# A change to a kernel

A Trainium2 kernel in raw Bass. Each change is traced through the code before it is run; then its result is given, and at the end why.

## The inputs

From the reference program:

~~~python
kernel_name = 'mk_decoder_preln_d1_seqx_r4_4040d3'
~~~

The reference program's inputs, by name, type and shape:

~~~text
x: float32 [16, 128, 256]
ctx_1024: float32 [16, 128, 256]
L0_attn_w_q: float32 [256, 256]
L0_attn_w_k: float32 [256, 256]
L0_attn_w_v: float32 [256, 256]
L0_xattn_Wq: float32 [8, 128, 256]
L0_xattn_bq: float32 [8, 128]
L0_xattn_Wk: float32 [8, 128, 256]
L0_xattn_bk: float32 [8, 128]
L0_xattn_Wv: float32 [8, 128, 256]
L0_xattn_bv: float32 [8, 128]
L0_xattn_Wc: float32 [256, 1024]
L0_xattn_bc: float32 [256]
L0_ffn_rw1: float32 [256, 256]
L0_ffn_rb1: float32 [256]
L0_ffn_rw2: float32 [256, 8]
L0_ffn_rb2: float32 [8]
L0_ffn_ew1: float32 [8, 256, 512]
L0_ffn_eb1: float32 [8, 512]
L0_ffn_ew2: float32 [8, 512, 256]
L0_ffn_eb2: float32 [8, 256]
~~~

## The kernel

This version passes the check below. Parts that the changes do not touch are left out, as marked.

~~~python
from contextlib import ExitStack
import numpy as np
import concourse.bass as bass
from concourse import mybir
F32 = mybir.dt.float32
F16 = mybir.dt.float16
BF16 = mybir.dt.bfloat16
U32 = mybir.dt.uint32
I32 = mybir.dt.int32
ALU = mybir.AluOpType
ACT = mybir.ActivationFunctionType
AX = mybir.AxisListType.X
P = 128
B, L, D = 16, 128, 256
GB = 4
G = B // GB
# ... lines 17 to 21 left out
E, HID = 8, 512
MC = HID // P
# ... lines 24 to 26 left out
UP = 256.0
DOWN = 1.0 / (UP * UP)
MID = 16.0
MID_DOWN = 1.0 / (MID * UP)
# ... lines 31 to 34 left out
class Room:
    def __init__(self, ap):
        self.ap, self.at = ap, 0
    def take(self, a, b):
        view = self.ap[:, self.at:self.at + a * b].rearrange("p (a b) -> p a b", a=a)
        self.at += a * b
        assert self.at <= self.ap.shape[1]
        return view
    def cells(self, n, dt=F32):
        words = -(-n * (2 if dt is F16 else 4) // 4)
        view = self.ap[:, self.at:self.at + words]
        self.at += words
        assert self.at <= self.ap.shape[1]
        return view if dt is F32 else view.bitcast(dt)
    def grid(self, a, b, dt=F32):
        return self.cells(a * b, dt).rearrange("p (a b) -> p a b", a=a)
# ... lines 51 to 56 stand in the diff
CHOOSE, NEW_COUNTS, NEW_LANES = 3, 6, 8
FULL = -(-(OLD * L * 2 - E * (P - 1)) // P)
REST = (B * L * 2 - FULL * P + E * (P - 1)) // P
assert FULL + REST == TILES
WORDS_FULL = -(-FULL // STEPS)
WORDS = WORDS_FULL - (-REST // STEPS)
JO, JN = 2 * OLD, 2 * GB
FAR = 16384
SKIP = 8192
RW = ROW // 2
CONSTS = (("before", P), ("iota_p", P), ("iota_t", TILES), ("steps", B), ("less", E * E), ("token", B), ("iota8", E),
          ("ident", P), ("octal", STEPS))
def column(t):
    return t if t < FULL else t - FULL + WORDS_FULL * STEPS
def decoder(nc, a, out):
# ... lines 72 to 78 stand in the diff
    split = nc.dram_tensor("split", [P, PARTS, MC, 2, D], F16, kind="Internal").ap()
    with ExitStack() as ctx:
        def sb(name, shape, dt=F32):
            return ctx.enter_context(nc.sbuf_tensor(name, shape, dt))
        def bank(name):
            return ctx.enter_context(nc.psum_tensor(name, [P, 512], F32))
        def sem(name):
            return ctx.enter_context(nc.semaphore(name))
        eidx, dc, identh = sb("eidx", [P, B, 2]), sb("dc", [P, sum(n for _, n in CONSTS)]), sb("identh", [P, P], F16)
        up_f, up, down = (sb("up_f", [P, E, KC * HID]), sb("up", [P, E, MC, 2, D], F16), sb("down", [P, E, MC, 2, D], F16))
        row = sb("row", [P, GB, ROW], F16)
        ge, gs, g1, g2 = (sb(n, [P, GB]) for n in ("ge", "gs", "g1", "g2"))
        m1, m2 = sb("m1", [P, GB, E]), sb("m2", [P, GB, E])
        room, cols = Room(dc), {}
        for name, n in CONSTS:
            cols[name] = room.cells(n)
        before, iota_p, iota_t, steps, less, token, iota8, ident, octal = (cols[k] for k, _ in CONSTS)
        room = Room(up_f[:].rearrange("p e n -> p (e n)").bitcast(F16))
        w2h, w2l = room.take(KC, 3072), room.take(KC, 3072)
        w1h, w1l = room.take(KC, 768), room.take(KC, 768)
        r1h, r1l = sb("r1h", [P, KC, D], F16), sb("r1l", [P, KC, D], F16)
        wch, wcl = sb("wch", [P, H, D], F16), sb("wcl", [P, H, D], F16)
        rw2s = sb("rw2s", [P, KC, E])
        rb1s, rb1half = sb("rb1s", [P, KC]), sb("rb1half", [P, KC])
        rb2s = sb("rb2s", [P, E])
        bias = sb("bias", [P, 3 * H])
        bcs = sb("bcs", [P, D])
        cst = sb("cst", [P, 2 * P + 5 * P])
        cosT = cst[:, 0:P]
        sinT = cst[:, P:2 * P]
        masks = sb("masks", [P, 5, P], BF16)
        identb = sb("identb", [P, P], BF16)
        still = sb("still", [P, TOK], F16)
        nhalf = sb("nhalf", [P, GB])
        room = Room(up[:, 0:E // 2].rearrange("p e m k d -> p (e m k d)").bitcast(F32))
        cg = room.take(KC, TOK)
        qr, kr, v1 = room.take(KC, TOK), room.take(KC, TOK), room.take(GB, D)
        xn = sb("xn", [P, GB, D])
        room = Room(up[:, E // 2:E].rearrange("p e m k d -> p (e m k d)"))
        xTh, xTl, cTh, cTl = (room.take(KC, TOK) for _ in range(4))
        nh, nl = (room.take(GB, D) for _ in range(2))
        stats, mv = sb("stats", [P, GB, 6]), sb("mv", [P, GB, 2])
        veps, rstd, rstd_up = sb("veps", [P, GB]), sb("rstd", [P, GB]), sb("rstd_up", [P, GB])
        rope = sb("rope", [P, 4, TOK])
        small = sb("small", [P, 2 * GB * P + GB * D])
        room = Room(small)
        p1, pT1, xg = room.take(GB, P), room.take(GB, P), room.take(GB, D)
        mx1, nm1, sum1, inv1 = (sb(n, [P, GB]) for n in ("mx1", "nm1", "sum1", "inv1"))
# ... lines 127 to 133 stand in the diff
        oTh, oTl = (room.cells(2 * H * P, F16).rearrange("p (s h t) -> p s h t", s=2, h=H) for _ in range(2))
        x1, x2 = room.take(GB, D), room.take(GB, D)
        rTh, rTl = sb("rTh", [P, KC, TOK], F16), sb("rTl", [P, KC, TOK], F16)
        xb, th = rope[:, 0:2, :], rope[:, 2:4, :]
        lg, mx8 = sb("lg", [P, GB, E]), sb("mx8", [P, GB, E])
        ix8 = sb("ix8", [P, GB, E], U32)
        gd = sb("gd", [P, GB])
        ixf = sb("ixf", [P, GB, 2])
        raws, halved = sb("raws", [P, 2 * MC * D]), sb("halved", [P, 2 * MC * 2 * D], F16)
        raw = [raws[:, k * MC * D:(k + 1) * MC * D].rearrange("p (m d) -> p m d", m=MC) for k in range(2)]
        halves = [halved[:, k * MC * 2 * D:(k + 1) * MC * 2 * D].rearrange("p (m k d) -> p m k d", m=MC, k=2)
# ... lines 145 to 156 left out
        tpA_full, tpA_free = sem("tpA_full"), sem("tpA_free")
        tpB_full, tpB_free = sem("tpB_full"), sem("tpB_free")
        pj_full, pj_free = (sem("pj0_full"), sem("pj1_full")), (sem("pj0_free"), sem("pj1_free"))
        sc_full, sc_free = (sem("sc0_full"), sem("sc1_full")), (sem("sc0_free"), sem("sc1_free"))
        ov_full, ov_free = sem("ov_full"), sem("ov_free")
        op_full, op_free = sem("op_full"), sem("op_free")
        TPA, TPB, PJ, SC, OV, OP = 7, 6, 18, (8, 6), 2, 6
        PROJ = 14
        HALVES = (slice(0, GB // 2), slice(GB // 2, GB))
        const_in, w1_in, wk_in, wv_in, wq_in = (sem(n) for n in ("const_in", "w1_in", "wk_in", "wv_in", "wq_in"))
        wc_in, r_in, xg_in, cg_in, table_in, bc_in = (
            sem(n) for n in ("wc_in", "r_in", "xg_in", "cg_in", "table_in", "bc_in"))
        ready, nhalf_set = sem("ready"), sem("nhalf_set")
        last_tanh, last_hid = sem("last_tanh"), sem("last_hid")
        w1_hi, w1_lo, w2_hi, w2_lo, r1_hi, r1_lo = (
            sem(n) for n in ("w1_hi", "w1_lo", "w2_hi", "w2_lo", "r1_hi", "r1_lo"))
        ln = {k: {s: sem(f"ln{k}_{s}") for s in ("stats", "aggr", "var", "pow", "rstd", "xn", "hi", "lo")}
              for k in (1, 2, 3)}
        c_hi, c_lo = sem("c_hi"), sem("c_lo")
        rope_add = sem("rope_add")
        max1, neg1, inv1_done, x1_bias = (
            sem(n) for n in ("max1", "neg1", "inv1_done", "x1_bias"))
        neg2, inv2_done, norm2 = (sem(n) for n in ("neg2", "inv2_done", "norm2"))
        base_done, r_tanh, r_hid = (sem(n) for n in ("base_done", "r_tanh", "r_hid"))
        top8, top8i, gdiff, gexp, gsum, gate1, gate2, ixf_done, hot, wrow, wrow2 = (
            sem(n) for n in ("top8", "top8i", "gdiff", "gexp", "gsum", "gate1", "gate2", "ixf_done", "hot", "wrow",
                             "wrow2"))
        still_set = sem("still_set")
        wc_hi, wc_lo, bv_full, bc_done, o_hi = (sem(n) for n in ("wc_hi", "wc_lo", "bv_full", "bc_done", "o_hi"))
        kept, waited = sem("kept"), sem("waited")
        raw_in, halves_out = [sem(f"raw_in{k}") for k in range(2)], [sem(f"halves_out{k}") for k in range(2)]
        part_hi, part_lo = sem("part_hi"), sem("part_lo")
# ... lines 189 to 192 left out
        row_out, base_out, up_hi, up_lo = (sem(n) for n in ("row_out", "base_out", "up_hi", "up_lo"))
        up_in, split_up_in, split_in = sem("up_in"), sem("split_up_in"), sem("split_in")
        spare_in, spare_hi, spare_lo = [sem(f"spare_in{q}") for q in range(3)], sem("spare_hi"), sem("spare_lo")
        room = Room(small)
        hot_old, hot_new = room.cells(2 * OLD * E), room.cells(2 * GB * E)
        both = room.grid(B, E, F16)
# ... lines 199 to 201 left out
        slot, sloti, ti, ri = room.cells(JO + JN), room.cells(JO + JN, I32), room.cells(JO + JN, I32), room.cells(JO + JN, I32)
        tf, rf = room.cells(JO + JN, F16), room.cells(JO + JN)
        sign, signed = room.cells(B), room.cells(JO + JN)
        inv, mag, size, isneg, iszero, dsum = (room.cells(REST) for _ in range(6))
        texp, digits = room.cells(WORDS * STEPS), room.grid(WORDS, STEPS)
        packed = room.cells(WORDS)
        below = room.grid(REST, E)
        pay = room.cells((JO + JN) * REST, F16)
        (count, full_n, full_first, quota, used, used_s, first_s, open_, off_o, off_n, rest_n, rest_first, last_t, shift_o,
         shift_n, left, left_n) = (room.cells(E) for _ in range(17))
        sooner, sooner_n = room.grid(G, TILES // SLOTS), room.cells(G)
# ... lines 213 to 220 stand in the diff
        got = [room.cells(RW, U32) for _ in range(SLOTS)]
        room = Room(up_f[:, E // 2:E].rearrange("p e n -> p (e n)"))
        hT = [room.grid(MC, P) for _ in range(SLOTS)]
        hTh = [room.grid(MC, P, F16) for _ in range(SLOTS)]
        hTl = [room.grid(MC, P, F16) for _ in range(SLOTS)]
# ... lines 226 to 231 stand in the diff
        beforeh, onesh, iotah = (sb(n, [P, P], F16) for n in ("beforeh", "onesh", "iotah"))
        gate = [sb(f"gate{s}", [P, 1]) for s in range(STEPS)]
        src_row, dst_row = sb("src_row", [P, TILES], U32), sb("dst_row", [P, TILES], U32)
        texp_i, packed_i = sb("texp_i", [P, WORDS * STEPS], I32), sb("packed_i", [P, WORDS], I32)
        early_i, euler = sb("early_i", [P, G], I32), sb("euler", [P, GB])
        tp, hb, yb = sc0, (pj0, pj1, op), (sc1, tpA, tpB)
# ... lines 238 to 244 stand in the diff
        gathered = [sem(f"gathered{s}") for s in range(SLOTS)]
# ... lines 246 to 252 stand in the diff
        picked_t = picked.rearrange("(k g p b) d -> k g p b d", k=2, b=GB, g=G)
        out_t = out.rearrange("b p d -> (b p) d").rearrange("(g p b) d -> g p b d", b=GB, g=G)
        block = ctx.enter_context(nc.Block())
        @block.sync
        def _(sp):
            sp.sem_inc(row_out, 16)
# ... lines 259 to 267 left out
            sp.dma_start(bcs[:], bcd.rearrange("(a n) -> a n", a=1).broadcast_to([P, D])).then_inc(bc_in, 16)
# ... lines 269 to 272 left out
            sp.dma_start(rb2s[:], rb2.rearrange("(a n) -> a n", a=1).broadcast_to([P, E])).then_inc(r_in, 16)
# ... lines 274 to 313 left out
                    spare_raw(2, part_lo, PARTS)
                sp.wait_ge(wrow2, r + 1)
                sp.dma_start(rows_t[r], row[:].bitcast(U32)).then_inc(row_out, 16)
            sp.wait_ge(pj_full[0], PJ * (G - 1) + PROJ)
            sp.wait_ge(pj_full[1], PJ * (G - 1) + PROJ)
            sp.dma_start(up_f[:, 0, :], late[:, 0, :]).then_inc(up_in, 16)
            for k in range(2):
# ... lines 321 to 336 stand in the diff
            sp.dma_start(resid.rearrange("p (g b) d -> p g b d", b=GB),
                         base.rearrange("(g p b) d -> p g b d", b=GB, g=G)).then_inc(resid_in, 16)
            sp.wait_ge(early_done, 1)
            def scattered_for(k):
                n = sp.value_load(early_i[0:1, k:k + 1], min_val=16, max_val=16 * (TILES // SLOTS))
                for s in range(SLOTS):
                    sp.wait_ge(scattered[s], n)
# ... lines 344 to 354 left out
        def _(pool):
# ... lines 356 to 362 left out
            def front(g, r=None):
                for i, dst in enumerate((qr, kr)):
                    pool.wait_ge(pj_free[0], PJ * g + i + 1)
                    pool.wait_ge(pj_free[1], PJ * g + i + 1)
                    if r is not None:
                        pool.wait_ge(max1, g)
                    pool.tensor_tensor(dst[:, 0, :], rope[:, 0, :], rope[:, 2, :], ALU.add)
                    pool.tensor_tensor(dst[:, 1, :], rope[:, 3, :], rope[:, 1, :], ALU.subtract)\
                        .then_inc(rope_add, 1)
                    if i == 0 and r is not None:
                        power(3, r)
                power(2, g)
                if r is None:
# ... lines 376 to 379 left out
            def back(g, more):
                for n in range(8):
                    if n == 0 and more:
                        power(1, g + 1)
                    if n >= 2:
                        pool.wait_ge((tpA_full, tpB_full)[n % 2],
                                     (TPA * g + 3, TPB * g + 2)[n % 2] + (n - 2) // 2 + 1)
                    pool.wait_ge(inv2_done, 8 * g + n + 1)
                    for k in (slice(0, 2), slice(2, 4)):
                        pool.tensor_tensor(pn2[:, n % 2, k], p2[:, n % 2, k],
# ... lines 390 to 398 left out
            def gather(t):
                s = t % SLOTS
                if t >= SLOTS:
                    pool.wait_ge(tp_free, t - SLOTS + 1)
                    pool.wait_ge(gated, t - SLOTS + 1)
                known = B if t >= FULL else OLD
                pool.indirect_dma_start(got[s], None, rows[0:known * L],
                                        bass.IndirectOffsetOnAxis(src_row[:, t:t + 1], 0),
                                        bounds_check=known * L - 1, oob_is_err=False).then_inc(gathered[s], 16)
            def scatter(t):
# ... lines 409 to 413 left out
                if t + LAG + 1 < TILES:
                    pool.wait_ge(h_lo, t + LAG + 1)
                pool.wait_ge(y_free, t + 2)
                pool.indirect_dma_start(picked, bass.IndirectOffsetOnAxis(dst_row[:, t:t + 1], 0), ys[s], None,
# ... lines 418 to 443 left out
        def _(act):
            copy = lambda out, in_, scale=1.0: act.activation(out, in_, ACT.Copy, scale=scale)
            def high(k, n, dst, bs=slice(0, GB)):
                act.wait_ge(ln[k]["xn"], n + 1)
                copy(dst, xn[:, bs]).then_inc(ln[k]["hi"], 1)
            def early(g, part):
                if part == 0:
                    act.wait_ge(cg_in, 16 * (g + 1))
                    copy(cTh[:], cg[:], UP).then_inc(c_hi, 1)
                else:
                    act.wait_ge(tpA_full, TPA * (g - 1) + 3)
                    high(1, g, nh[:])
            def turned(g):
                act.wait_ge(tpA_full, TPA * g + 1)
                copy(xTh[:], tpA[:].bitcast(F16)).then_inc(tpA_free, 1)
            def project(g, kind, js):
                for j in js:
# ... lines 461 to 464 left out
                    if kind == 1:
                        h0 = 512 * (j % 2)
                        copy(v2[:, j // 2, h0:h0 + 512], pj[s][:], DOWN).then_inc(pj_free[s], 1)
# ... lines 468 to 482 left out
            def part_high(r, k):
# ... lines 484 to 486 left out
                copy(halves[c][:, :, 0, :], raw[c][:], UP).then_inc(part_hi, 1)
            def weights_high(i, q, src):
                act.wait_ge(q, 16)
                copy(w2h[:, :, 1024 * i:1024 * i + 1024], src, UP).then_inc(w2_hi, 1)
            def front(g, r=None, final=False):
                if r is not None:
                    part_high(r, 1)
                for i, (bank_, full, free, use) in enumerate(((ov, ov_full, ov_free, OV * g), (op, op_full, op_free, OP * g))):
                    act.wait_ge(full, use + 1)
                    copy(v1[:, 2 * i:2 * i + 2, :], bank_[:], DOWN).then_inc(free, 1)
                if r is None:
                    weights_high(1, wv_in, wvf)
                project(g, 0, range(2))
                if r is not None:
# ... lines 501 to 503 left out
                if r is None:
# ... lines 505 to 511 left out
                act.wait_ge(tpA_full, TPA * g + 2)
                copy(pT1[:], tpA[:]).then_inc(tpA_free, 1)
                if r is not None:
                    act.wait_ge(sc_full[0], SC[0] * r + 7)
                    copy(rTh[:], sc0[:].bitcast(F16)).then_inc(sc_free[0], 1)
                project(g, 1, range(1))
                if r is not None:
# ... lines 519 to 523 left out
                if r is not None:
                    act.wait_ge(rope_add, 2 * g + 2)
                    router(r, SC[0] * r + 6, SC[1] * r + 4)
                else:
                    act.wait_ge(r_in, 64)
                    copy(r1h[:], r1f, UP).then_inc(r1_hi, 1)
                    copy(rb1half[:], rb1s[:], 0.5).then_inc(r1_hi, 1)
                    project(g, 1, range(4, 6))
                high(2, g, nh[:])
                project(g, 1, range(4 if r is not None else 6, 8))
                act.wait_ge(tpA_full, TPA * g + 3)
                copy(xTh[:], tpA[:].bitcast(F16)).then_inc(tpA_free, 1)
                if final:
                    spare_high(1)
                if r is None:
                    act.wait_ge(wc_in, 16)
                    copy(wch[:], wcf, UP).then_inc(wc_hi, 1)
                project(g, 2, range(1))
                if r is not None:
                    gate_exp(r)
            def up_high():
                act.wait_ge(up_in, 16)
                copy(up[:, E // 2, :, 0, :], up_f[:, 0, :].rearrange("p (m d) -> p m d", m=MC), UP).then_inc(up_hi, 1)
            def spare_high(q):
# ... lines 548 to 550 left out
                if q == 2:
                    act.wait_ge(tpB_full, TPB * (G - 1) + 2)
                copy(up[:, SPARE[q], :, 0, :], spare[q].rearrange("p (m d) -> p m d", m=MC), UP).then_inc(spare_hi, 1)
            def back(g, more):
# ... lines 555 to 558 left out
                for n in range(8 + 4):
                    if n >= 4:
# ... lines 561 to 565 left out
                        copy(oTh[:, (m // 2) % 2, hh:hh + 4, :].rearrange("p a b -> p (a b)"), pj[m % 2][:], MID)\
                            .then_inc(o_hi, 1)
                    if more and n == 8:
                        early(g + 1, 0)
                    if more and n == 11:
                        part_high(g, 0)
                        turned(g + 1)
                    if not more and n == 6:
                        up_high()
# ... lines 575 to 582 stand in the diff
                    if n >= 2:
                        act.wait_ge(norm2, 16 * g + 2 * n - 2)
                    act.wait_ge(neg2, 8 * g + n + 1)
                    for i in range(4):
                        last = act.activation(p2[:, s, i, :], sc[s][:, i * P:(i + 1) * P], ACT.Exp,
                                              bias=nm2[:, s, i:i + 1], scale=1.0,
# ... lines 589 to 593 left out
            copy(w1h, w1f, UP).then_inc(w1_hi, 1)
            high(1, 0, nh[:])
            act.wait_ge(cg_in, 16)
            copy(cTh[:], cg[:], UP).then_inc(c_hi, 1)
# ... lines 598 to 609 left out
            def last_turned(h):
                act.wait_ge(tpA_full, TPA * G + h + 1)
                t = slice(h * 2 * P, (h + 1) * 2 * P)
                copy(rTh[:, :, t], tpA[:].bitcast(F16).rearrange("p (c t) -> p c t", c=KC)[:, :, t]).then_inc(tpA_free, 1)
# ... lines 614 to 619 left out
            def take(t):
                act.wait_ge(tp_full, t + 1)
                copy(xt[t % SLOTS][:].rearrange("p a b -> p (a b)"), tp[:].bitcast(F16)[:, 0:4 * P]).then_inc(tp_free, 1)
            def silu(t):
# ... lines 624 to 628 left out
                e = act.value_load(texp_i[0:1, bass.ds(column(t), 1)], min_val=0, max_val=E - 1)
                act.wait_ge(h_full, t + 1)
                for m in range(MC):
                    last = act.activation(hT[s][:, m, :], hb[s][:, m * P:(m + 1) * P], ACT.Silu,
                                          bias=b1[:, bass.ds(e * MC + m, 1)], scale=DOWN)
                last.then_inc(silu_done, 1)
                act.wait_ge(silu_done, t + 1)
                if t >= SLOTS:
                    act.wait_ge(y_full, t - SLOTS + 1)
                act.activation(hTh[s][:], hT[s][:], ACT.Copy, scale=MID).then_inc(h_hi, 1)
# ... lines 639 to 662 left out
        def _(dve):
# ... lines 664 to 674 left out
            def normed(k, n, src, bs=slice(0, GB)):
                dve.wait_ge(ln[k]["pow"], n + 1)
                dve.tensor_scalar(rstd_up[:, bs], rstd[:, bs], UP, None, ALU.mult).then_inc(ln[k]["rstd"], 1)
                dve.wait_ge(ln[k]["rstd"], n + 1)
                for b in range(bs.start, bs.stop):
                    last = dve.tensor_scalar(xn[:, b, :], src[:, b, :], mv[:, b, 0:1], rstd_up[:, b:b + 1],
                                             ALU.subtract, ALU.mult)
                last.then_inc(ln[k]["xn"], 1)
            def low(k, n, hi, dst, bs=slice(0, GB)):
                dve.wait_ge(ln[k]["xn"], n + 1)
                dve.wait_ge(ln[k]["hi"], n + 1)
                dve.tensor_tensor(dst, xn[:, bs], hi, ALU.subtract).then_inc(ln[k]["lo"], 1)
            def context_low(g):
                dve.wait_ge(c_hi, g + 1)
                dve.scalar_tensor_tensor(out=cTl[:], in0=cg[:], scalar=UP, in1=cTh[:], op0=ALU.mult,
                                         op1=ALU.subtract).then_inc(c_lo, 1)
            def early(g, part):
# ... lines 692 to 698 left out
                else:
                    dve.wait_ge(tpB_full, TPB * (g - 1) + 2)
                    low(1, g, nh[:], nl[:])
            def turned(g):
                dve.wait_ge(tpB_full, TPB * g + 1)
                dve.tensor_copy(xTl[:], tpB[:].bitcast(F16)).then_inc(tpB_free, 1)
            def weights_low2(i, src):
                dve.wait_ge(w2_hi, i + 1)
                dve.scalar_tensor_tensor(out=w2l[:, :, 1024 * i:1024 * i + 1024], in0=src, scalar=UP,
                                         in1=w2h[:, :, 1024 * i:1024 * i + 1024], op0=ALU.mult,
                                         op1=ALU.subtract).then_inc(w2_lo, 1)
            def part_low(r, k):
                dve.wait_ge(part_hi, 4 * r + k + 1)
                dve.scalar_tensor_tensor(out=halves[k % 2][:, :, 1, :], in0=raw[k % 2][:], scalar=UP,
                                         in1=halves[k % 2][:, :, 0, :], op0=ALU.mult, op1=ALU.subtract).then_inc(part_lo, 1)
            def weights_low():
                dve.wait_ge(up_hi, 1)
                dve.scalar_tensor_tensor(out=up[:, E // 2, :, 1, :], in0=up_f[:, 0, :].rearrange("p (m d) -> p m d", m=MC),
                                         scalar=UP, in1=up[:, E // 2, :, 0, :], op0=ALU.mult,
                                         op1=ALU.subtract).then_inc(up_lo, 1)
            def spare_low(q):
                dve.wait_ge(spare_hi, q + 1)
                dve.scalar_tensor_tensor(out=up[:, SPARE[q], :, 1, :], in0=spare[q].rearrange("p (m d) -> p m d", m=MC),
                                         scalar=UP, in1=up[:, SPARE[q], :, 0, :], op0=ALU.mult,
                                         op1=ALU.subtract).then_inc(spare_lo, 1)
            def base_half(h):
                bs = HALVES[h]
                dve.wait_ge(ln[3]["xn"], G + h)
                dve.scalar_tensor_tensor(out=x2[:, bs], in0=xn[:, bs], scalar=1.0 / UP, in1=x2[:, bs], op0=ALU.mult,
# ... lines 728 to 731 left out
            def last_turned(h):
                dve.wait_ge(tpB_full, TPB * G + h + 1)
                t = slice(h * 2 * P, (h + 1) * 2 * P)
                dve.tensor_copy(rTl[:, :, t], tpB[:].bitcast(F16).rearrange("p (c t) -> p c t", c=KC)[:, :, t])\
# ... lines 736 to 745 left out
            def rows_low(r):
                normed(3, r, x2)
                dve.wait_ge(ln[3]["xn"], r + 1)
                dve.scalar_tensor_tensor(out=x2[:], in0=xn[:], scalar=1.0 / UP, in1=x2[:], op0=ALU.mult,
                                         op1=ALU.add).then_inc(base_done, 1)
                low(3, r, row[:, :, 0:D], row[:, :, D:2 * D])
            def router_turned(r, u1):
                dve.wait_ge(sc_full[1], u1 + 1)
                dve.tensor_copy(rTl[:], sc1[:].bitcast(F16)).then_inc(sc_free[1], 1)
# ... lines 755 to 762 left out
            def choose(r, bank_, full, free, use):
# ... lines 764 to 777 left out
                dve.tensor_tensor(gd[:], mx8[:, :, 1], mx8[:, :, 0], ALU.subtract).then_inc(gdiff, 1)
# ... lines 779 to 782 left out
                dve.tensor_copy(eidx[:, bass.ds(r * GB, GB), :], ixf[:]).then_inc(kept, 1)
# ... lines 784 to 800 left out
            def front(g, r=None, final=False):
# ... lines 802 to 859 left out
                dve.wait_ge(tpB_full, TPB * g + 2)
                dve.tensor_copy(xTl[:], tpB[:].bitcast(F16)).then_inc(tpB_free, 1)
                if r is None:
                    dve.wait_ge(r1_hi, 1)
                    dve.scalar_tensor_tensor(out=r1l[:], in0=r1f, scalar=UP, in1=r1h[:], op0=ALU.mult,
                                             op1=ALU.subtract).then_inc(r1_lo, 1)
# ... lines 866 to 869 left out
                    dve.scalar_tensor_tensor(out=wcl[:], in0=wcf, scalar=UP, in1=wch[:], op0=ALU.mult,
                                             op1=ALU.subtract).then_inc(wc_lo, 1)
# ... lines 872 to 875 left out
            def done(ins):
                step[0] += 1
                ins.then_inc(chain, 1)
# ... lines 879 to 902 left out
            def slots_of(hot_k, place, first_j, n):
                at = 2 * E * (first_j // 2)
                flat = placed[:, at:at + 2 * n * E]
# ... lines 906 to 909 left out
            def tile_experts(first, tiles, count_, at):
# ... lines 911 to 915 left out
                done(dve.tensor_reduce(texp[:, at:at + count_], below[:, 0:count_, :], AX, ALU.add))
                settled()
                done(dve.tensor_scalar(texp[:, at:at + count_], texp[:, at:at + count_], float(E - 1), None, ALU.min))
            def pack(w0, w1):
                settled()
                c = slice(w0 * STEPS, w1 * STEPS)
                dve.tensor_copy(texp_i[:, c], texp[:, c]).then_inc(texp_done, 1)
                done(dve.tensor_tensor(digits[:, w0:w1, :], texp[:, c].rearrange("p (i s) -> p i s", s=STEPS),
                                       octal.unsqueeze(1).to_broadcast([P, w1 - w0, STEPS]), ALU.mult))
# ... lines 925 to 931 left out
            def constants():
                dve.tensor_copy(beforeh[:], before)
# ... lines 934 to 955 left out
            def old_places():
# ... lines 957 to 972 left out
                dve.tensor_tensor(open_, count, used_s, ALU.subtract)
# ... lines 974 to 992 left out
            def sources(use, n, at):
# ... lines 994 to 999 left out
                dve.tensor_scalar(src_row[:, at:at + n], mag[:, 0:n], -1.0, 0.0, ALU.add, ALU.max).then_inc(idx_done, 1)
            def targets(n, at):
# ... lines 1002 to 1007 left out
                dve.tensor_tensor(dst_row[:, at:at + n], dsum[:, 0:n], iszero[:, 0:n], ALU.add).then_inc(dst_done, 1)
# ... lines 1009 to 1058 left out
            def hidden_low(t):
                s = t % SLOTS
                dve.wait_ge(h_hi, t + 1)
                dve.scalar_tensor_tensor(out=hTl[s][:], in0=hT[s][:], scalar=MID, in1=hTh[s][:], op0=ALU.mult,
                                         op1=ALU.subtract).then_inc(h_lo, 1)
            def take(t):
                s = t % SLOTS
                if t in (0, FULL):
                    dve.wait_ge(texp_done, (0, FULL).index(t) + 1)
                e = dve.value_load(texp_i[0:1, bass.ds(column(t), 1)], min_val=0, max_val=E - 1)
                dve.wait_ge(gathered[s], 16 * (t // SLOTS + 1))
                if t >= STEPS:
# ... lines 1071 to 1083 stand in the diff
                    dve.wait_ge(sc_free[s], (SC[0] * g + 1, SC[1] * g)[s] + n // 2 + 1)
                    if n >= 2:
                        dve.wait_ge(norm2, 16 * g + 2 * n - 2)
                    dve.reciprocal(inv2[:, s, :], sum2[:, s, :]).then_inc(inv2_done, 1)
                def transposed(m):
                    full, free, src = ((tpA_full, tpA_free, tpA), (tpB_full, tpB_free, tpB))[m % 2]
                    dve.wait_ge(full, ((TPA * g + 3), (TPB * g + 2))[m % 2] + m // 2 + 1)
                    if m >= 2:
                        dve.wait_ge(pj_full[m % 2], PJ * g + PROJ + m // 2)
                    dve.tensor_copy(pT2[:, m % 2].rearrange("p a b -> p (a b)"), src[:]).then_inc(free, 1)
                def outputs_low(m):
                    hh = 4 * (m % 2)
                    dve.wait_ge(o_hi, 8 * g + m + 1)
                    dve.scalar_tensor_tensor(out=oTl[:, (m // 2) % 2, hh:hh + 4, :].rearrange("p a b -> p (a b)"),
                                             in0=pj[m % 2][:], scalar=MID,
                                             in1=oTh[:, (m // 2) % 2, hh:hh + 4, :].rearrange("p a b -> p (a b)"),
                                             op0=ALU.mult, op1=ALU.subtract).then_inc(pj_free[m % 2], 1)
# ... lines 1101 to 1160 left out
                if not more:
# ... lines 1162 to 1171 left out
                    dve.wait_ge(op_free, OP * g + 2 + 2)
                    norm(3, G - 1, x2, HALVES[0])
                    residual(2, op)
                    pack(0, WORDS_FULL)
                    weights_low()
                    normed(3, G - 1, x2, HALVES[0])
# ... lines 1178 to 1186 stand in the diff
            dve.wait_ge(const_in, 16)
            dve.tensor_copy(identh[:], ident).then_inc(ready, 1)
            normed(1, 0, xg)
            dve.wait_ge(w1_hi, 1)
            dve.scalar_tensor_tensor(out=w1l[:], in0=w1f, scalar=UP, in1=w1h[:], op0=ALU.mult,
                                     op1=ALU.subtract).then_inc(w1_lo, 1)
# ... lines 1193 to 1205 left out
            dve.sem_inc(y_free, 1)
# ... lines 1207 to 1210 left out
            for t in range(TILES + LAG):
                if t + 2 < TILES:
                    take(t + 2)
                if t >= LAG:
                    weigh_out(t - LAG)
# ... lines 1216 to 1240 left out
                if t == NEW_LANES + 2:
                    tile_experts(rest_first, left_n, REST, WORDS_FULL * STEPS)
# ... lines 1243 to 1264 left out
        def _(pe):
            def transposes(bankA, bankB, hi, lo, fullA, fullB, lows, n):
                for dst, src, full in ((bankA, hi, fullA), (bankB, lo, fullB)):
                    if full is fullB:
                        pe.wait_ge(lows, n)
                    view = dst[:].bitcast(F16)
# ... lines 1271 to 1280 left out
            def turn_tokens(g, after=True):
                pe.wait_ge(ln[1]["hi"], g + 1)
                if after:
                    pe.wait_ge(tpA_free, TPA * g)
                    pe.wait_ge(tpB_free, TPB * g)
                transposes(tpA, tpB, lambda b, c: nh[:, b, c * P:(c + 1) * P],
                           lambda b, c: nl[:, b, c * P:(c + 1) * P], tpA_full, tpB_full, ln[1]["lo"], g + 1)
# ... lines 1288 to 1326 left out
            def front(g, r=None):
                pe.wait_ge(tpA_free, TPA * g + 1)
                pe.wait_ge(tpB_free, TPB * g + 1)
                for i in range(4):
                    if r is not None or i >= 2:
# ... lines 1332 to 1335 left out
                for i, (bank_, full, free, use) in enumerate(first):
                    if r is not None:
# ... lines 1338 to 1343 left out
                if r is None:
# ... lines 1345 to 1350 left out
                if r is None:
# ... lines 1352 to 1354 left out
                pe.matmul(sc0[:], identb[:], masks[:, 0:1, :].to_broadcast([P, 4, P]), start=True, stop=True,
                          skip_group_check=True)
                for b in range(GB):
                    s = slice(b * P, (b + 1) * P)
                    for c in range(KC):
                        last = pe.matmul(sc0[:, s], qr[:, c, s], kr[:, c, s], start=False,
                                         stop=(c == KC - 1), skip_group_check=True)
                last.then_inc(sc_full[0], 1)
                project(g, 0, range(4, 8))
                if r is not None:
# ... lines 1365 to 1369 left out
                last.then_inc(tpA_full, 1)
# ... lines 1371 to 1374 left out
                pe.wait_ge(tpA_free, TPA * g + 2)
# ... lines 1376 to 1396 left out
            def ranks(bs, use_counted, free):
# ... lines 1398 to 1400 left out
                pe.matmul(ov[:, 0:n_all * E], beforeh[:], both[:, bs].rearrange("p b e -> p (b e)"), start=True, stop=True,
                          skip_group_check=True)
                for b in range(n_all):
                    n = n_all - b
                    ins = pe.matmul(ov[:, (b + 1) * E:(n_all + 1) * E].rearrange("p (n e) -> p n e", n=n), onesh[:],
                                    both[:, bs.start + b:bs.start + b + 1, :].to_broadcast([P, n, E]), start=False, stop=True,
                                    skip_group_check=True)
                ins.then_inc(ov_full, 1)
            def table(entries, tiles, paid, lanes, free):
# ... lines 1410 to 1412 left out
                for j in range(entries):
                    ins = pe.matmul(ov[:, 0:tiles], hot_r[:, j, :], pay[:, j * tiles:(j + 1) * tiles],
                                    start=(j == 0), stop=(j == entries - 1))
                ins.then_inc(ov_full, 1)
            def turn(t):
# ... lines 1418 to 1420 left out
                g = got[s].bitcast(F16)
                v = tp[:].bitcast(F16)
                for j in range(4):
                    ins = pe.transpose(v[:, j * P:(j + 1) * P], g[:, j * P:(j + 1) * P], identh[:])
                ins.then_inc(tp_full, 1)
            def back(g, more):
                pe.wait_ge(tpA_free, TPA * g + 3)
                pe.wait_ge(tpB_free, TPB * g + 2)
                project(g, 2, range(5))
                def turn_quad(m):
                    dst, full, free, use = ((tpA, tpA_full, tpA_free, TPA * g + 3),
                                            (tpB, tpB_full, tpB_free, TPB * g + 2))[m % 2]
                    pe.wait_ge(free, use + m // 2)
                    for i in range(4):
                        if i % 2 == 0:
                            pe.wait_ge(norm2, 16 * g + 2 * m + i // 2 + 1)
                        last = pe.transpose(dst[:, i * P:(i + 1) * P], pn2[:, m % 2, i, :], ident)
                    last.then_inc(full, 1)
                def scores(n):
# ... lines 1440 to 1445 left out
                    pe.matmul(sc[s][:], identb[:],
                              masks[:, 1 + 2 * (n % 2):3 + 2 * (n % 2), :].unsqueeze(2).to_broadcast([P, 2, 2, P]),
                              start=True, stop=True, skip_group_check=True)
                    if n == 0:
                        pe.wait_ge(pj_free[1], PJ * g + 12)
                    for i in range(4):
                        if n == 1:
                            pe.wait_ge(pj_free[i % 2], PJ * g + PROJ - 1 + i // 2)
                        last = pe.matmul(sc[s][:, i * P:(i + 1) * P], qT[:, h0 + i, t], kT[:, h0 + i, t],
                                         start=False, stop=True, skip_group_check=True)
                    last.then_inc(sc_full[s], 1)
                for n in range(8 + 4):
# ... lines 1458 to 1467 left out
                    if n == 2 or 4 <= n < 11:
                        m = max(n - 3, 0)
                        b, h0 = m // 2, 4 * (m % 2)
                        free, use = ((tpA_free, TPA * g + 3), (tpB_free, TPB * g + 2))[m % 2]
                        pe.wait_ge(free, use + m // 2 + 1)
                        pe.wait_ge(pj_free[m % 2], PJ * g + PROJ + m // 2)
                        for i in range(4):
                            h = h0 + i
                            last = pe.matmul(pj[m % 2][:, i * P:(i + 1) * P], v2[:, b, h * DH:(h + 1) * DH],
                                             pT2[:, m % 2, i, :], start=True, stop=True)
# ... lines 1478 to 1501 left out
            def keep_warm(bank_, count):
                for _ in range(count):
                    pe.matmul(bank_[:], still[:, 0:P], still[:], start=True, stop=True, skip_group_check=True)
# ... lines 1505 to 1518 left out
            def last_rows(h):
                pe.wait_ge(ln[3]["hi"], G + h)
                pe.wait_ge(tpA_free, TPA * G + h)
                pe.wait_ge(tpB_free, TPB * G + h)
                for dst, at, full in ((tpA, 0, tpA_full), (tpB, D, tpB_full)):
                    if at == D:
                        pe.wait_ge(ln[3]["lo"], G + h)
                    view = dst[:].bitcast(F16)
                    for c in range(KC):
                        for b in range(HALVES[h].start, HALVES[h].stop):
                            last = pe.transpose(view[:, c * TOK + b * P:c * TOK + (b + 1) * P],
                                                row[:, b, at + c * P:at + (c + 1) * P], identh[:])
                    last.then_inc(full, 1)
            def last_hidden(h):
                t = slice(h * 2 * P, (h + 1) * 2 * P)
                pe.wait_ge(tpA_free, TPA * G + h + 1)
                pe.wait_ge(tpB_free, TPB * G + h + 1)
# ... lines 1536 to 1549 left out
            down_rows = down[:].rearrange("p e m k d -> p (e m k d)")
# ... lines 1551 to 1554 left out
            def experts():
                w = pe.snap(next_turn, min_val=0, max_val=E ** STEPS - 1)
                return [(w >> (3 * k)) & (E - 1) for k in range(STEPS)]
            def step(t, e, before):
                s, q = t % SLOTS, (t - LAG) % SLOTS
                if t < 1 or t == TILES - 1:
                    pe.wait_ge(tp_free, t + 1)
                for m in range(MC):
                    j = 0
                    for c in range(KC) if e is not None else ():
                        for w, x in ((0, c), (0, KC + c), (1, c)):
                            at = e * (2 * MC * D) + ((c * HID + m * P) // D * 2 + w) * D + m * P % D
                            ins = pe.matmul(hb[s][:, m * P:(m + 1) * P], up_rows[:, bass.ds(at, P)], xt[s][:, x, :],
                                            start=(j == 0), stop=(j == 3 * KC - 1))
                            j += 1
                    if m == MC - 1 and e is not None:
                        ins.then_inc(h_full, 1)
                    if before is None:
                        continue
                    if m == 0:
# ... lines 1575 to 1585 stand in the diff
            pe.wait_ge(packed_done, 1)
            load(0)
            before, own = None, experts()
            last_rows(0)
            pe.wait_ge(up_lo, 1)
            pe.wait_ge(spare_lo, 3)
            pe.wait_ge(split_up_in, 16)
            for t in range(TILES + LAG):
                k = column(t) % STEPS
                if k == 0 and 0 < t < TILES:
                    before, own = own, experts()
                if t == LAG:
# ... lines 1598 to 1604 stand in the diff
                if k == LOAD_AT and column(t) // STEPS + 1 < WORDS and t < TILES:
                    if column(t) // STEPS + 1 == WORDS_FULL:
                        pe.wait_ge(packed_done, 2)
                    load(column(t) // STEPS + 1)
                if t + 2 < TILES:
                    turn(t + 2)
# ... lines 1611 to 1621 left out
                    table(JO + JN, REST, 2, JO // 8 + 1, RANK_NEW)
def extra_data(np, n, data):
    f = np.float32
    p = np.arange(P)
    row = lambda v: np.tile(np.asarray(v, f), (P, 1))
    up_w = n["L0_ffn_ew1"].reshape(E, KC, P, HID).transpose(2, 0, 1, 3).reshape(P, E, KC * HID)
    down_w = n["L0_ffn_ew2"].reshape(E, MC, P, D).transpose(2, 0, 1, 3).reshape(P, E, MC * D)
# ... lines 1629 to 1637 stand in the diff
        (P * np.arange(B)[None, :] + p[:, None] + 1).astype(f), row(np.arange(E)), np.eye(P, dtype=f),
        row(float(E) ** np.arange(STEPS))], axis=1)
def build(nc, a, out):
    decoder(nc, a, out)
def shape_constants(np):
    f = np.float32
    i = np.arange(D // 2, dtype=f)
    theta = np.power(f(10000.0), (f(-2.0) * (i - f(1.0)) / f(D)).astype(f)).astype(f)
    ang = (np.arange(L, dtype=f)[:, None] * theta[None, :]).astype(f)
    q = np.arange(L)[:, None]
    k = np.arange(L)[None, :]
    masks = [np.where(k <= q, 0.0, NEG)]
    for d in (1, 2, 4, 8):
        off = k - q
        ok = (off % d == 0) & (off // d >= -((WIN - 1) // 2)) & (off // d <= WIN - 1 - (WIN - 1) // 2)
        masks.append(np.where(ok, 0.0, NEG))
    return np.concatenate([np.cos(ang).T, np.sin(ang).T] + masks, axis=1).astype(f)
def kernel(**inputs):
    import numpy as np
    import concourse.bacc as bacc
    from concourse.bass_utils import run_bass_kernel_spmd
    def chunks(a):
        return a.reshape(KC, P, -1).transpose(1, 0, 2)
    n = {k: np.asarray(v) for k, v in inputs.items()}
    wq, wk, wv = n["L0_attn_w_q"], n["L0_attn_w_k"], n["L0_attn_w_v"]
    data = {
        "x": n["x"],
        "ctx": n["ctx_1024"].reshape(G, TOK, KC, P).transpose(0, 3, 2, 1),
        "w1": chunks(np.concatenate([wq[0::2], wq[1::2], wk[0::2], wk[1::2], wv], axis=0).T),
        "w2": chunks(np.concatenate([n["L0_xattn_" + w].reshape(H * DH, D) for w in ("Wk", "Wv", "Wq")], axis=0).T),
        "wc": n["L0_xattn_Wc"].T.reshape(H, DH, D).transpose(1, 0, 2),
        "xbias": np.concatenate([n["L0_xattn_" + w].T for w in ("bq", "bk", "bv")], axis=1),
        "bc": n["L0_xattn_bc"],
        "rw1": chunks(n["L0_ffn_rw1"]),
        "rb1": n["L0_ffn_rb1"].reshape(KC, P).T,
        "rw2": chunks(n["L0_ffn_rw2"]),
        "rb2": n["L0_ffn_rb2"],
        "consts": shape_constants(np),
    }
    extra_data(np, n, data)
    nc = bacc.Bacc("TRN2", target_bir_lowering=False, num_devices=1)
    arrays, aps = {}, {}
    for name, a in data.items():
        arrays["in_" + name] = np.ascontiguousarray(a)
        aps[name] = nc.dram_tensor("in_" + name, a.shape, mybir.dt.from_np(a.dtype), kind="ExternalInput").ap()
# ... lines 1683 to 1686 left out
~~~

## The check

Each version is built for the chip and then run in the instruction-level simulator with its race detector on. The run must end, and the outputs must be finite and agree with the reference within bounds. A version can fail by a data race, a semaphore race, a deadlock, NaN or inf, wrong values, a read of memory that it has not written, or a refusal by the build. The simulator fills memory that was never written with NaN and refuses most reads of bytes that still belong to an earlier tile.

## Change 1, to the kernel above

~~~diff
--- before.py
+++ after.py
@@ -51,6 +51,7 @@
 SLOTS = 3
 STEPS = 6
 LAG = 2
+SIDES = 2 * LAG + 1
 TILES = (B * L * 2 + E * (P - 1)) // P
 TRAIL = 2 * LAG + SLOTS
 OLD = B - GB
@@ -72,7 +73,7 @@
     (x, ctxt, w1a, w2a, wca, xbias, bcd, rw1, rb1, rw2, rb2, consts, disp, staged, late) = (
         a[k] for k in ("x", "ctx", "w1", "w2", "wc", "xbias", "bc", "rw1", "rb1", "rw2", "rb2", "consts", "disp", "staged",
                        "late"))
-    eb1, eb2, pick_expert = (a[k] for k in ("eb1", "eb2", "pick_expert"))
+    eb1, eb2 = a["eb1"], a["eb2"]
     rows = nc.dram_tensor("rows", [B * L, ROW // 2], U32, kind="Internal").ap()
     picked = nc.dram_tensor("picked", [2 * B * L, D], F32, kind="Internal").ap()
     base = nc.dram_tensor("resid", [B * L, D], F32, kind="Internal").ap()
@@ -127,7 +128,8 @@
         room = Room(down[:].rearrange("p e m k d -> p (e m k d)").bitcast(F32))
         kT, qT = room.take(H, TOK), room.take(H, TOK)
         v2 = sb("v2", [P, GB, H * DH])
-        p2, pn2, pT2 = (sb(n, [P, 2, 4, P]) for n in ("p2", "pn2", "pT2"))
+        soft, pT2 = sb("soft", [P, 2, 2, 4, P]), sb("pT2", [P, 2, 4, P])
+        p2, pn2 = soft[:, 0], soft[:, 1]
         nm2, sum2, inv2 = (sb(n, [P, 2, 4]) for n in ("nm2", "sum2", "inv2"))
         outs = sb("outs", [P, B * D])
         room = Room(outs)
@@ -213,8 +215,7 @@
         ends, ends_old = room.cells(G), room.cells(G - 1)
         hot_r = raws[:].bitcast(F16).rearrange("p (j n) -> p j n", n=P)
         room = Room(halved[:].bitcast(F32))
-        b1, b2f, b2, b2l = room.cells(E * MC), room.cells(D), room.cells(D, F16), room.cells(D, F16)
-        pick = room.cells(E * P, F16)
+        b1 = room.cells(E * MC)
         hot_t = room.cells((JO + JN) * REST)
         placed = room.cells(2 * B * E)
         room = Room(cst)
@@ -226,6 +227,9 @@
         xt = [room.grid(4, P, F16) for _ in range(SLOTS)]
         room = Room(wch[:].rearrange("p h d -> p (h d)").bitcast(F32))
         ys = [room.cells(D) for _ in range(SLOTS)]
+        b2 = soft[:].rearrange("p a b c d -> p (a b c d)")
+        side = pT2[:].rearrange("p a b c -> p (a b c)")
+        yb2 = [side[:, i * D:(i + 1) * D] for i in range(SIDES - 1)] + [room.cells(D)]
         resid = v2[:].rearrange("p b n -> p (b n)").rearrange("p (b d) -> p b d", b=B)
         z0 = up_f[:, 0:E // 2].rearrange("p e n -> p (e n)").rearrange("p (b d) -> p b d", b=B)
         z1 = outs[:].rearrange("p (b d) -> p b d", b=B)
@@ -238,7 +242,7 @@
         USE = OV * G
         RANK_OLD, TABLE_OLD, HIDDEN, LOGITS = USE + 1, USE + 2, (USE + 3, USE + 5), USE + 7
         RANK_NEW, TABLE_NEW = USE + 8, USE + 9
-        small_in, b2_hi, b2_lo, b2_lo_in = (sem(n) for n in ("small_in", "b2_hi", "b2_lo", "b2_lo_in"))
+        small_in, b2_in = sem("small_in"), sem("b2_in")
         chain, counted, hot_t_done, pay_done, lanes_done = (
             sem(n) for n in ("chain", "counted", "hot_t_done", "pay_done", "lanes_done"))
         idx_done, dst_done, texp_done, packed_done = (sem(n) for n in ("idx_done", "dst_done", "texp_done", "packed_done"))
@@ -246,7 +250,7 @@
         scattered = [sem(f"scattered{s}") for s in range(SLOTS)]
         tp_full, tp_free, gated = sem("tp_full"), sem("tp_free"), sem("gated")
         h_full, silu_done, h_hi, h_lo = (sem(n) for n in ("h_full", "silu_done", "h_hi", "h_lo"))
-        y_full, y_free = sem("y_full"), sem("y_free")
+        y_full, y_free, biased = sem("y_full"), sem("y_free"), sem("biased")
         z0_in, z1_in = ([sem(f"z{k}_in{g}") for g in range(G)] for k in range(2))
         early_done, out_done = sem("early_done"), sem("out_done")
         summed, fin_done, resid_in = sem("summed"), sem("fin_done"), sem("resid_in")
@@ -321,16 +325,15 @@
                 sp.wait_ge(halves_out[k], 16 * (PARTS // 2) + 16)
             sp.dma_start(up[:, 0:E // 2], split[:, E:PARTS]).then_inc(split_up_in, 16)
             sp.dma_start(b1, eb1).then_inc(small_in, 16)
-            sp.dma_start(b2f, eb2).then_inc(small_in, 16)
-            sp.dma_start(pick, pick_expert).then_inc(small_in, 16)
             sp.wait_ge(sc_full[0], SC[0] * (G - 1) + 5)
             sp.wait_ge(sc_full[1], SC[1] * (G - 1) + 4)
             for i in range(4):
                 sp.dma_start(down[:, 2 * i:2 * i + 2], split[:, 2 * i:2 * i + 2]).then_inc(split_in, 16)
-            sp.wait_ge(b2_lo, 1)
-            sp.dma_start(b2[E:2 * E, :], b2l[0:E, :]).then_inc(b2_lo_in, 16)
             sp.wait_ge(wrow2, G)
             sp.dma_start(rows_t[G - 1], row[:].bitcast(U32)).then_inc(row_out, 16)
+            sp.wait_ge(tpA_full, TPA * G)
+            sp.wait_ge(tpB_full, TPB * G)
+            sp.dma_start(b2, eb2.rearrange("(a n) -> a n", a=1).broadcast_to([P, E * D])).then_inc(b2_in, 16)
             sp.wait_ge(base_done, G + 1)
             sp.dma_start(base_t[G - 1], x2[:]).then_inc(base_out, 16)
             sp.wait_ge(base_out, 16 * G + 16)
@@ -575,8 +578,7 @@
                     if not more and n == 8:
                         act.preload_act_table(ACT.Silu)
                     if not more and n == 10:
-                        act.wait_ge(small_in, 48)
-                        copy(b2, b2f, UP).then_inc(b2_hi, 1)
+                        act.wait_ge(small_in, 16)
                     if n >= 8:
                         continue
                     s = n % 2
@@ -1071,13 +1073,20 @@
                     dve.wait_ge(y_free, t - STEPS + 2)
                 dve.tensor_scalar(gate[t % STEPS][:], got[s].bitcast(F32)[:, bass.ds(e + D, 1)], MID_DOWN, None,
                                   ALU.mult).then_inc(gated, 1)
+                if t == 0:
+                    dve.wait_ge(b2_in, 16)
+                dve.wait_ge(gated, t + 1)
+                dve.tensor_scalar(yb2[t % SIDES], b2[:, bass.ds(e * D, D)], gate[t % STEPS][:], MID * UP,
+                                  ALU.mult, ALU.mult).then_inc(biased, 1)
             def weigh_out(t):
                 s = t % SLOTS
                 if t >= SLOTS:
                     dve.wait_ge(scattered[s], 16 * (t // SLOTS))
                 dve.wait_ge(y_full, t + 1)
                 g = gate[t % STEPS]
-                dve.tensor_scalar(ys[s], yb[s][:, 0:D], g[:], None, ALU.mult).then_inc(y_free, 1)
+                dve.wait_ge(biased, t + 1)
+                dve.scalar_tensor_tensor(out=ys[s], in0=yb[s][:, 0:D], scalar=g[:], in1=yb2[t % SIDES], op0=ALU.mult,
+                                         op1=ALU.add).then_inc(y_free, 1)
             def back(g, more):
                 def sums(n):
                     s = n % 2
@@ -1178,9 +1187,6 @@
                     rows_low_half(0)
                     residual(3, sc1)
                     targets(FULL, 0)
-                    dve.wait_ge(b2_hi, 1)
-                    dve.scalar_tensor_tensor(out=b2l[0:E, :], in0=b2f[0:E, :], scalar=UP, in1=b2[0:E, :], op0=ALU.mult,
-                                             op1=ALU.subtract).then_inc(b2_lo, 1)
                 dve.wait_ge(op_free, OP * (g + 1))
             dve.wait_ge(xg_in, 16)
             norm(1, 0, xg)
@@ -1575,11 +1581,11 @@
                         pe.wait_ge(h_lo, t - LAG + 1)
                     at = before * (2 * MC * D) + m * 2 * D
                     for w, x in ((0, hTh), (1, hTh), (0, hTl)):
-                        pe.matmul(yb[q][:, 0:D], x[q][:, m, :], down_rows[:, bass.ds(at + w * D, D)],
-                                  start=(m == 0 and w == 0 and x is hTh), stop=False, skip_group_check=True)
+                        ins = pe.matmul(yb[q][:, 0:D], x[q][:, m, :], down_rows[:, bass.ds(at + w * D, D)],
+                                        start=(m == 0 and w == 0 and x is hTh), stop=(m == MC - 1 and x is hTl),
+                                        skip_group_check=True)
                 if before is not None:
-                    pe.matmul(yb[q][:, 0:D], pick[:, bass.ds(before * P, P)], b2, start=False, stop=True,
-                              skip_group_check=True).then_inc(y_full, 1)
+                    ins.then_inc(y_full, 1)
             pe.wait_ge(sc_free[0], SC[0] * (G - 1) + 5)
             turn(0)
             turn(1)
@@ -1598,7 +1604,6 @@
                     pe.wait_ge(op_free, OP * G)
                     pe.wait_ge(sc_free[1], SC[1] * (G - 1) + 4)
                     pe.wait_ge(split_in, 64)
-                    pe.wait_ge(b2_lo_in, 16)
                 old = column(t - LAG) % STEPS
                 same = t >= TILES or column(t) // STEPS == column(t - LAG) // STEPS
                 step(t, own[k] if t < TILES else None, (own if same else before)[old] if t >= LAG else None)
@@ -1629,9 +1634,7 @@
     data["staged"] = np.concatenate([down_w, up_w[:, 0:E // 2]], axis=1).reshape(P, PARTS, MC, D)
     data["late"] = up_w[:, E // 2:E]
     data["eb1"] = n["L0_ffn_eb1"].reshape(E, MC, P).transpose(2, 0, 1).reshape(P, E * MC)
-    data["pick_expert"] = np.repeat(np.tile(16.0 * np.eye(E), (2, 1)), P, axis=1).astype(np.float16)
-    data["pick_expert"] = np.concatenate([data["pick_expert"], np.zeros((P - 2 * E, E * P), np.float16)])
-    data["eb2"] = np.concatenate([n["L0_ffn_eb2"], np.zeros((P - E, D), n["L0_ffn_eb2"].dtype)])
+    data["eb2"] = n["L0_ffn_eb2"].reshape(E * D)
     data["disp"] = np.concatenate([
         (p[:, None] < p[None, :]).astype(f), row(p), row(np.arange(TILES)), row(P * np.arange(B)),
         row((np.arange(E)[None, :] < np.arange(E)[:, None]).reshape(-1)),
~~~

### Trace

1. The diff, hunk by hunk.
- `SIDES = 2 * LAG + 1`, which is 5.
- The `pick_expert` input goes; `eb2` becomes a flat E*D = 2048 vector.
- `p2` and `pn2` become halves of `soft`, [P, 2, 2, 4, 128].
- `halved` loses `b2f`, `b2`, `b2l` and `pick`; `hot_t` and `placed` move down.
- `b2` overlays `soft`; `yb2` has four slots over `pT2` and one after `ys` in `wch`.
- Semaphores: `b2_hi`, `b2_lo`, `b2_lo_in` go; `b2_in` and `biased` come.
- SP: the `b2f`, `pick` and `b2l` DMAs go, with the wait on `b2_lo`; a broadcast DMA to `b2` is issued after the `wrow2` wait, the last rows store and waits on `tpA_full`, `tpB_full`.
- ACT: `small_in` 48 becomes 16, and the cast goes.
- DVE: `take` writes `yb2`; `weigh_out` adds it; the `b2_hi` wait and the low part go.
- PE: the bias matmul goes; the last down matmul carries stop and `y_full`; the `b2_lo_in` wait goes.

2. Space and shapes. `soft` holds 2*2*4*128 = 2048 words, equal to E*D. `pT2` holds 1024 words, four slots of 256. `wch` is H*256 fp16; `v2` as `resid` gives H*DH = 1024 with DH = 128, so H = 8 and 1024 words. `ys` takes 768 and the last slot 256, exactly 1024; the assert holds. In `halved` the new total is 32 + 32*22 + 256 = 992 of 2048 words.

3. Do `hot_t` and `placed`, now in the first half of `halved`, meet a pending store of `halves[0]`? Their first writers and their guards are in left-out lines, so nothing is concluded there. `b1` is loaded after SP's `halves_out` waits for both k.

4. Arithmetic. `gate` is g*MID_DOWN, and MID_DOWN*MID*UP = 1, so `yb2` is g*b2[e]. The matmul sum carries MID*UP and is scaled by `gate`. Sum: g*(y + b2). Slice `e * D` ends at most at 2048. `scalar_tensor_tensor` has one PSUM tensor input and one SBUF tensor input; the Trainium skill's PSUM page allows VectorE one PSUM input. Values and legality agree.

5. Is `soft` free when the DMA lands? `turn_quad` adds four increments to each of `tpA_full` (7*3+3 to 28) and `tpB_full` (6*3+2 to 24), which are TPA*G and TPB*G. Those transposes are the last reads of `pn2`, and each waits on `norm2`, set by Pool after reading `p2`. The SP waits cover both.

6. `yb2` slots. `take(5)` rewrites slot 0, read by `weigh_out(0)`. The loop runs `take(4)`, `weigh_out(0)` at t=2 and `take(5)` at t=3. The `y_free` wait starts only at t=6. Between them stands `dve.wait_ge(gated, t + 1)`, whose increment comes from a DVE instruction issued after `weigh_out(0)`; VectorE is strict FIFO, per the skill's PSUM page. The kernel's `normed` likewise marks four operations by its last one. The reuse is closed, and `biased` closes the read.

7. `pT2` as target: its last PE reads feed `pj`, then ACT's `o_hi`, then DVE's `outputs_low`, before `take(0)`. The `wch` slot is first written by `take(4)`, after DVE consumed the last output in `residual(3, sc1)`. Both are ordered as far as printed.

8. Removed waits. PE's first write of `sc1` as `yb[0]` still waits on `op_free` OP*G, `sc_free[1]` and `split_in`. ACT's `small_in` has one remaining DMA, 16. The final down matmul (m = 3, `hTl`) has stop True and `y_full`; start falls on m = 0, w = 0, `hTh`. Nothing is lost here.

9. Can the new wait in `take(0)` be met? DVE: `if t == 0: dve.wait_ge(b2_in, 16)`. The only increment is SP's DMA, issued behind `sp.wait_ge(wrow2, G)`. So `take(0)` finishes only after `wrow2` has reached 4. The earlier SP loop stores `rows_t[r]` at `wrow2` r + 1, so the fourth increment belongs to the last group's routing.

10. When is the last group routed? PE before its loop runs `turn(0)`, `turn(1)`, `load(0)`, `last_rows(0)`, some waits, then `for t`; that stretch is printed without a gap and contains no `last_hidden` and no logits. The router's hidden and logits for the last group therefore come inside PE's tile loop. The `ov` uses agree: RANK_OLD and TABLE_OLD at USE+1 and +2, HIDDEN at +3 and +5, LOGITS at +7, RANK_NEW at +8.

11. On DVE, the loop begins with `take(t + 2)`, that is `take(2)` at t=0, so `take(0)` and `take(1)` come before the loop. `CHOOSE, NEW_COUNTS, NEW_LANES = 3, 6, 8` are schedule positions: `if t == NEW_LANES + 2` uses one of them as a loop trip. The call of `choose` for the last group is in left-out lines; CHOOSE = 3 places it at trip 3, after `take(5)`. That is the purpose of the old/new split too: `gather` reads only OLD rows for t < FULL = 17.

12. Could PE move far enough alone? In `take(0)` the gate write increments `gated` to 1 before the `b2_in` wait, so Pool may gather tile 3. Tile 4 needs `gated` 2, and PE's trip 2 needs `h_lo` from DVE. PE therefore gets no further than trip 2. Even if PE produced logits earlier, DVE's `choose` stands behind its own blocked `take(0)`. DVE waits on `b2_in`; SP waits on `wrow2` 4; `wrow2` 4 waits on DVE. A cycle.

13. Did the old order have this cycle? Before, SP waited for `b2_lo`, which DVE gave in `back(G-1)`, ahead of any take; `take` awaited nothing that SP issued after `wrow2`. The cycle is new. The `tpA_full` and `tpB_full` waits do not help, as they stand after the `wrow2` wait.

14. Weighing: memory reuse, arithmetic and removed waits hold on the printed lines. The placement of the `b2` DMA behind `wrow2` G closes a ring with `take(0)` on every schedule. One unseen piece is the exact `choose` call, located by CHOOSE and the PE order. The forecast is a hang at DVE's first tile.

Verdict before the run: it deadlocks (chance of passing: 12 in 100).

### Result

The version deadlocked.

~~~text
DeadlockException: Deadlock detected!
simulate(): machine quiescent with 17 timeline(s) still parked — deadlock:
  Core 0: SP waits for DVE, DVE waits for SP.
  The program has branches, so an instruction said to be still to come may never run.
  Core 0: SP is stuck at I-154 (DMACopy, kernel.py:333): wrow2 (Sem184) is 3 and must be >= 4. DVE I-4334 (TensorTensor, kernel.py:802) would add 1, but comes 111 instructions after I-4057, where DVE is stuck.
  Core 0: DVE is stuck at I-4057 (EventSemaphore, just before kernel.py:1079): b2_in (Sem212) is 0 and must be >= 16. SP
~~~

## Trying a fix

Step 12's ring is the message's: SP I-154 holds at `wrow2` 3 of 4, DVE I-4057 at `b2_in` 0 of 16; the print is cut after. The `b2` load must precede the `wrow2` wait, keeping its `tpA_full` and `tpB_full` guards.

~~~diff
--- before.py
+++ after.py
@@ -330,9 +330,9 @@
             for i in range(4):
                 sp.dma_start(down[:, 2 * i:2 * i + 2], split[:, 2 * i:2 * i + 2]).then_inc(split_in, 16)
-            sp.wait_ge(wrow2, G)
-            sp.dma_start(rows_t[G - 1], row[:].bitcast(U32)).then_inc(row_out, 16)
             sp.wait_ge(tpA_full, TPA * G)
             sp.wait_ge(tpB_full, TPB * G)
             sp.dma_start(b2, eb2.rearrange("(a n) -> a n", a=1).broadcast_to([P, E * D])).then_inc(b2_in, 16)
+            sp.wait_ge(wrow2, G)
+            sp.dma_start(rows_t[G - 1], row[:].bitcast(U32)).then_inc(row_out, 16)
             sp.wait_ge(base_done, G + 1)
             sp.dma_start(base_t[G - 1], x2[:]).then_inc(base_out, 16)
~~~

The load now needs only the last attention transposes, 28 and 24, which PE issues in `back` before DVE's first tile, so `b2_in` no longer depends on `wrow2` 4. Counts and space stay. Open risks: `hot_t` and `placed` now overlie `halves[0]`, whose guard is not printed, and the five `yb2` slots rest on VectorE order. A pass is likelier than not. Chance of passing: 72 in 100.

The patched version passed the check.

The pass confirms that the ring is gone and that the layout and the `yb2` reuse raise no report; the patched version was not run on a chip. The patch cures the fault and gives up no part of the change. "Needs only" omits SP's earlier waits, such as `sc_full` at 29 and 22. "Must precede" holds on SP's queue; another queue with the same guards could also issue the load.

## Why change 1 failed

The code's order decides: an engine passes a wait only once it is met, and issues nothing behind it before. Before the change no wait in `take` for an early tile named a transfer behind `wrow2`; only tiles from FULL = 17 on gather from the last rows. A chip would hang too (not run): the Trainium skill's page on debugging hangs names unsatisfiable semaphore waits as a cause.

The trace in hindsight. Steps 9 and 12 decided the case and hold. Step 13's "`take` awaited nothing that SP issued after `wrow2`" is true of direct waits and early tiles only: from t = 17 `take` waits for a gather over the rows of all B batches, the last of which SP stores behind that wait. Step 11's "CHOOSE = 3 places it at trip 3" was a guess from a constant, with the call left out; the message puts the increment behind DVE's stuck wait but does not confirm the trip. Step 3 left the first writers of `hot_t` and `placed` open; the patched version keeps that layout and passed. The recounts hold: 992 of 2048 words, 28 and 24, `take(5)` after `weigh_out(0)`.

To carry over. When a change adds a DMA to a queue and a wait for it on another engine, list every wait ahead of that DMA on its issuing engine, and check that none needs, directly or through other engines, an increment the waiting engine gives only after its new wait.
